# A change to a kernel

A Trainium2 kernel in raw Bass. Each change is traced through the code before it is run; then its result is given, and at the end why.

## The inputs

From the reference program:

~~~python
kernel_name = 'mk_flamingo_gated_d1_seqx_r8_ae7b15'
~~~

The reference program's inputs, by name, type and shape:

~~~text
x: float32 [8, 256, 256]
ctx_1024: float32 [8, 1601, 128]
g_xattn: float32 [1]
g_ffn: float32 [1]
L0_xattn_Wq: float32 [256, 2048]
L0_xattn_Wk: float32 [128, 2048]
L0_xattn_Wv: float32 [128, 2048]
L0_xattn_Wo: float32 [2048, 256]
L0_xattn_gq: float32 [128]
L0_xattn_gk: float32 [128]
L0_ffn_router_w: float32 [8, 256]
L0_ffn_gate_up_proj: float32 [8, 256, 1024]
L0_ffn_down_proj: float32 [8, 512, 256]
L0_ffn_shared_gate_w: float32 [256, 512]
L0_ffn_shared_up_w: float32 [256, 512]
L0_ffn_shared_down_w: float32 [512, 256]
~~~

## The kernel

This version passes the check below. Parts that the changes do not touch are left out, as marked.

~~~python
from contextlib import ExitStack
import concourse.bass as bass
from concourse import mybir
F32 = mybir.dt.float32
F16 = mybir.dt.float16
BF16 = mybir.dt.bfloat16
I32 = mybir.dt.int32
ALU = mybir.AluOpType
ACT = mybir.ActivationFunctionType
X = mybir.AxisListType.X
ds = bass.ds
P = 128
EPS = 1e-5
LN_P_SCALE = 6.931471805599453
P_SCALE = 1024.0
RSQRT_MAGIC = 1597463007
NEG = -3.0e38
class Chain:
    def __init__(self, eng, sem, base=0, carrier=None):
        self.eng, self.sem, self.base, self.n, self.carrier = eng, sem, base, 0, carrier
    def __call__(self, ins):
        self.n += 1
        ins.then_inc(self.sem, 1)
        self.eng.wait_ge(self.sem, self.base + self.n)
        if self.carrier is not None:
            self.eng.sem_inc(self.carrier, 1)
def among_first(t, n):
    return type(t) is int and t < n
def flamingo_layer(nc, x, ctx, g_xattn, g_ffn, Wq, Wk, Wv, Wo, gq, gk,
                   router_w, gate_up, down, sh_gate, sh_up, sh_down, out):
    B, SQ, DM = x.shape
    KV, DC = ctx.shape[1], ctx.shape[2]
    D = gq.shape[0]
    H = Wq.shape[1] // D
    QT, KT = SQ // P, DM // P
    NT = B * QT
    FT = KV // P
    LAST = KV - FT * P
    NKT = FT + 1
    NG = (NKT + 1) // 2
    INNER = H * D
    E, _, F2 = gate_up.shape
    FF = F2 // 2
    FTT = FF // P
    WC = KT * F2 + FTT * DM
    HG = H // 2
    NS = NT + E - 1
    LOGITS_AFTER, RANKS_AFTER = 1, 3
    FIRST = 10
    assert DC == P and D == P and SQ == 256 and H % 2 == 0
    CH = [(0, 401), (401, 400), (801, 400), (1201, 400)]
    assert CH[-1][0] + CH[-1][1] == KV
    KPAD = NKT * P
    CTX_SPLIT = {9: (P, slice(0, FT // 2)), 11: (P, slice(FT // 2, FT)), 13: (LAST, slice(FT, FT + 1))}
    AHEAD = 4
    RK_ROWS = {6: 0, 7: 1, 8: 2, 9: 3}
    PE_STEPS = "S4 S5 V S6 S7 D0 D1 D2 N0 D3 D4 D5 N1 D6 D7 D8 N2 D9 D10 D11 N3 D12"
    DVE_STEPS = "T0 O T1 L T2 T3 M0 T4 A T5 T6 T7 M1"
    PE_LAST = "V P0 P1 P2 P3 Q"
    ACT_LAST = "P0 P1 P2 P3 Q"
    DVE_LAST = "O L A P0 P1 P2 P3 Q"
    PE_END = "V G0 G1 G2 G3 G4 G5 G6"
    ACT_END = "G0 G1 G2 G3 G4 G5 G6"
    DVE_END = "O L A G0 G1 G2 G3 G4 G5 G6"
    KROWS = [P] * FT + [LAST]
    top = ExitStack()
    with top:
        def sem(name):
            return top.enter_context(nc.semaphore(name))
        def sb(name, shape, dt, stack=top):
            return stack.enter_context(nc.sbuf_tensor(name, shape, dt))
        x_all = sb("x_all", [P, NT, DM], F32)
        ident = sb("ident", [P, P], F32)
        before = sb("before", [P, P], BF16)
        ones_b = sb("ones_b", [P, P], BF16)
        OWN = 7
        NO = -(-NS // OWN) * OWN
        iota_s = sb("iota_s", [P, NO], F32)
        rev_e = sb("rev_e", [P, E], F32)
        upto = sb("upto", [P, E, E], F32)
        lnr = sb("lnr", [P, 3, NT], F32)
        lnx = sb("lnx", [P, 3, NT], F32)
        one_col = sb("one_col", [P, 2 * HG - 1], F32)
        gates = sb("gates", [P, 4], F32)
        g1 = sb("g1", [P, 1], F32)
        gcol = sb("gcol", [P, 3], F32)
        ssc = sb("ssc", [P, 3, NKT * H], F32)
        stats = sb("stats", [P, NT, 6], F32)
        mv = sb("mv", [P, NT, 2], F32)
        rs3 = sb("rs3", [P, 3, QT * HG], F32)
        rs_rows = sb("rs_rows", [HG, SQ], F32)
        rq = sb("rq", [P, QT, H], F32)
        nrq = sb("nrq", [P, QT, H], F32)
        mx4 = sb("mx4", [P, QT, 4], F32)
        mx = sb("mx", [P, QT], F32)
        nbias = sb("nbias", [P, QT], F32)
        psum_p = sb("psum_p", [P, 2, QT], F32)
        rden = sb("rden", [P, QT], F32)
        att = ExitStack()
        wq_hi = sb("wq_hi", [P, KT, INNER], F16, att)
        wq_lo = sb("wq_lo", [P, KT, INNER], F16, att)
        wk_hi = sb("wk_hi", [P, INNER], F16, att)
        wk_lo = sb("wk_lo", [P, INNER], F16, att)
        wkt_hi = sb("wkt_hi", [P, H, P], F16, att)
        wkt_lo = sb("wkt_lo", [P, H, P], F16, att)
        xnt_hi = sb("xnt_hi", [P, KT * SQ], F16, att)
        xnt_lo = sb("xnt_lo", [P, KT * SQ], F16, att)
        xn = sb("xn", [P, QT, DM], F32, att)
        q_hi = sb("q_hi", [P, 4, SQ], F16, att)
        q_lo = sb("q_lo", [P, 4, SQ], F16, att)
        q_sq = sb("q_sq", [P, 4, SQ], F32, att)
        k_sq = sb("k_sq", [P, 4, 512], F32, att)
        rkt = k_sq[0:H, :, :].rearrange("p g d -> p (g d)")[:, 0:KV]
        vo_hi = sb("vo_hi", [P, H, DM], F16, att)
        vo_lo = sb("vo_lo", [P, H, DM], F16, att)
        ctx_f = sb("ctx_f", [P, NKT, P], F32, att)
        ctx_hi = sb("ctx_hi", [P, NKT, P], F16, att)
        ctx_lo = sb("ctx_lo", [P, NKT, P], F16, att)
        ctxt_hi = sb("ctxt_hi", [P, KV], F16, att)
        ctxt_lo = sb("ctxt_lo", [P, KV], F16, att)
        w_f = sb("w_f", [P, FF], F32, att)
        w_16 = sb("w_16", [P, 2, FF], F16, att)
        SP = [[sb(f"sp{u}{t}", [P, KV], F32, att) for t in range(QT)] for u in range(2)]
        RK = [sb(f"rk_bcast{u}", [P, KV], F32, att) for u in range(2)]
        pq_hi = [sb(f"pq_hi{t}", [P, KPAD], F16, att) for t in range(QT)]
        pq_lo = [sb(f"pq_lo{t}", [P, KPAD], F16, att) for t in range(QT)]
        pt_hi = sb("pt_hi", [P, 2, QT, NKT, P], F16, att)
        pt_lo = sb("pt_lo", [P, 2, QT, NKT, P], F16, att)
        qp_hi = sb("qp_hi", [P, H, SQ], F16, att)
        qp_lo = sb("qp_lo", [P, H, SQ], F16, att)
        ot_hi = sb("ot_hi", [P, SQ], F16, att)
        ot_lo = sb("ot_lo", [P, SQ], F16, att)
        zeros = pt_hi[:, 1, 0, :, :].rearrange("p t k -> p (t k)").bitcast(F32)[:, 0:DM]
        ssk = ssc[:, 0, :].rearrange("p (t h) -> p t h", h=H)
        att.close()
        ffn = ExitStack()
        wsh = sb("wsh", [P, 2, WC], F16, ffn)
        rw_in = sb("rw_in", [P, DM], F32, ffn)
        rw = rw_in[0:E, :]
        xt_hi = sb("xt_hi", [P, NT, KT, P], F16, ffn)
        xt_lo = sb("xt_lo", [P, NT, KT, P], F16, ffn)
        xn2 = sb("xn2", [P, NT, DM], F32, ffn)
        rwt_hi = sb("rwt_hi", [P, KT, E], F16, ffn)
        rwt_lo = sb("rwt_lo", [P, KT, E], F16, ffn)
        ys_in = sb("ys_in", [P, NT, DM], F32, ffn)
        xs_in = sb("xs_in", [P, 4, DM], F32, ffn)
        w16 = sb("w16", [P, E, 2, WC], F16, ffn)
        w_hi, w_lo = w16[:, :, 0, :], w16[:, :, 1, :]
        silu = sb("silu", [P, 2, FF], F32, ffn)
        hmid = sb("hmid", [P, 2, FF], F32, ffn)
        ht_hi = sb("ht_hi", [P, 2, FTT, P], F16, ffn)
        ht_lo = sb("ht_lo", [P, 2, FTT, P], F16, ffn)
        xs_hi = sb("xs_hi", [P, 2, KT, P], F16, ffn)
        xs_lo = sb("xs_lo", [P, 2, KT, P], F16, ffn)
        ys_out = sb("ys_out", [P, 2, DM], F32, ffn)
        logit = sb("logit", [P, NT, E], F32, ffn)
        smax = sb("smax", [P, 4, NT], F32, ffn)
        eqs = sb("eqs", [P, NT, E], F32, ffn)
        onehot = sb("onehot", [P, NT, E], F32, ffn)
        onehot_b = sb("onehot_b", [P, NT, E], BF16, ffn)
        slot = sb("slot", [P, NT, E], F32, ffn)
        ecol = sb("ecol", [P, 4, E], F32, ffn)
        esum = sb("esum", [P, E, E], F32, ffn)
        etile = sb("etile", [P, E], I32, ffn)
        pos = sb("pos", [P, NT], F32, ffn)
        pos_i = sb("pos_i", [P, NT], I32, ffn)
        owner = sb("owner", [P, NO], F32, ffn)
        owners = sb("owners", [P, NO // OWN], F32, ffn)
        owners_i = sb("owners_i", [P, NO // OWN], I32, ffn)
        ffn.close()
        rk_dram = nc.dram_tensor("keys_inverse_norms", [H, KV], F32).ap()
        w16_dram = nc.dram_tensor("split_weights", [(E + 1) * P, 2 * WC], F16).ap()
        CHUNK = FF
        CHUNKS = WC // CHUNK
        EB = (E - 1).bit_length()
        xs_dram = nc.dram_tensor("sorted_tokens", [NS * P, DM], F32).ap()
        ys_dram = nc.dram_tensor("sorted_outputs", [NS * P, DM], F32).ap()
        bank = [top.enter_context(nc.psum_tensor(f"bank{i}", [P, 512], F32)) for i in range(8)]
        S_BANK, V_BANK = bank[0:4], bank[7]
        O_PS = [bank[6][:, u * SQ:(u + 1) * SQ] for u in range(2)]
        X_BANK = bank[7]
        logit_ps = X_BANK[:, KT * E:(KT + NT) * E]
        rank_ps = X_BANK[:, (KT + NT) * E:(KT + 3 * NT) * E]
        ld = {n: sem("ld_" + n) for n in ("x", "small", "wk", "wv", "wo", "wq")}
        c_done = sem("consts_done")
        w_split, wk_t, wk_ts, wv_t, wv_ts, vo_ps, vo_s = map(sem, (
            "wsplit", "wkt_ps", "wkt_split", "wvt_ps", "wvt_copied", "vo_ps", "vo_split"))
        setup_chain, ln_stats, ln_aggr = map(sem, ("setup_chain", "ln_stats", "ln_aggr"))
        ctx_ld, ctx_free, xn_ready = map(sem, ("ctx_ld", "ctx_free", "xn_ready"))
        tp_ps, tp_hi, tp_lo = map(sem, ("tp_ps", "tp_hi", "tp_lo"))
        kn_ps, kn_sq, kn_sum = map(sem, ("kn_ps", "kn_sq", "kn_sum"))
        q_ps, q_hi_s, q_lo_s, qp_ps, qp_hi_s, qp_lo_s, rq_ps = map(sem, (
            "q_ps", "q_hi_s", "q_lo_s", "qp_ps", "qp_hi_s", "qp_lo_s", "rq_ps"))
        rk_ready, rkt_tp, rk_stored, rq_ready = map(sem, ("rk_ready", "rkt_tp", "rk_stored", "rq_ready"))
        rk_ld = [sem("rk_loaded0"), sem("rk_loaded1")]
        prep_chain, max_chain, den_chain, ctx_split = map(sem, (
            "prep_chain", "max_chain", "den_chain", "ctx_hi_done"))
        s_sc, s_scd, s_nb, s_exp, s_hi, s_lo0, s_lo1, s_pv, s_oh, s_ol, s_vo, s_acc = map(sem, (
            "score_ps", "score_used", "bias_ready", "exp_done", "p_hi_done", "p_lo0_done",
            "p_lo1_done", "pv_done", "ot_hi_done", "ot_lo_done", "vo_done", "head_added"))
        pt_ld = [[sem(f"pt_landed{u}{t}") for t in range(QT)] for u in range(2)]
        f_small, f_w0, f_w1, f_xn, f_tp, f_thi, f_tlo, f_rt, f_rtc, f_lg, f_lgc, f_sel, f_sel2 = map(sem, (
            "f_small", "f_w0", "f_w1", "f_xn", "f_tp", "f_thi", "f_tlo", "f_rt", "f_rtc", "f_lg",
            "f_lgc", "f_sel", "f_sel2"))
        f_g, f_gu, f_silu, f_h, f_ht, f_hhi, f_hlo, f_y, f_acc, f_chain = map(sem, (
            "f_g", "f_gu", "f_silu", "f_h", "f_ht", "f_hhi", "f_hlo", "f_y", "f_acc", "f_chain"))
        f_xld = [sem(f"f_xs_loaded{n}") for n in range(4)]
        f_yst = [sem("f_ys_stored0"), sem("f_ys_stored1")]
        f_gat = [sem(f"f_gathered{n}") for n in range(4)]
        f_onehot, f_rank, f_pos, f_owner, f_xr, f_zero, f_scat, f_xsp, f_xsh, f_xsl, f_done = map(
            sem, ("f_onehot", "f_rank", "f_pos", "f_owner", "f_xr", "f_zero", "f_scattered", "f_xs_ps",
                  "f_xs_hi", "f_xs_lo", "f_done"))
        st = sem("stored")
        w_loaded, w_chain, w_stored = map(sem, ("w_loaded", "w_chain", "w_stored"))
        paced_dve, paced_pe, paced_pool, paced_sp = (sem("paced_" + e) for e in ("dve", "pe", "pool", "sp"))
        w_hi_s, gate_s, q_sq_s, rkt_c, ctx_lo_s = map(sem, ("w_hi_done", "gate_tanh", "q_squared", "rkt_copied", "ctx_lo_done"))
        rk_guess, rq_guess, rq_sum, rq_t, pool_chain, xt_ps, xt_hi_s, xt_lo_s, wk_th = map(sem, (
            "rk_guess", "rq_guess", "rq_sum", "rq_transposed", "pool_chain", "xt_ps", "xt_hi_s", "xt_lo_s", "wkt_hi_done"))
        PREP_STEPS = 2 + 2 * 2
        POOL_STEPS = 12 + 2 * (12 + 1)
        NEWTON = 3
        ln_chain = sem("ln_chain")
        gcol_s, vo_h = sem("gcol_ready"), sem("vo_hi_done")
        block = top.enter_context(nc.Block())
        stage_wk = [SP[0][0][:, 0:1024], SP[0][1][:, 0:1024]]
        stage_wv = [SP[1][0][:, 0:1024], SP[1][1][:, 0:1024]]
        stage_wo = [a[:, :, :].rearrange("p h q -> p (h q)").bitcast(F32) for a in (qp_hi, qp_lo)]
        wvt = RK
        four = lambda h: slice((h % 8) * P, (h % 8 + 4) * P)
        def splits3(pe, ps, lhs, rhs, start=True, stop=True):
            pe.matmul(ps, lhs[0], rhs[0], start=start, stop=False)
            pe.matmul(ps, lhs[0], rhs[1], start=False, stop=False)
            return pe.matmul(ps, lhs[1], rhs[0], start=False, stop=stop)
        def rsqrt(dve, chain, v, y, t):
            chain(dve.tensor_scalar(t.bitcast(I32), v.bitcast(I32), 1, None, ALU.logical_shift_right))
            chain(dve.tensor_scalar(y.bitcast(I32), t.bitcast(I32), -1.0, float(RSQRT_MAGIC), ALU.mult, ALU.add))
            for _ in range(NEWTON):
                chain(dve.tensor_tensor(t, y, y, ALU.mult))
                chain(dve.scalar_tensor_tensor(out=t, in0=t, scalar=-0.5, in1=v, op0=ALU.mult, op1=ALU.mult))
                chain(dve.scalar_tensor_tensor(out=y, in0=t, scalar=1.5, in1=y, op0=ALU.add, op1=ALU.mult))
        def guess(dve, chain, v, y, t):
            chain(dve.tensor_scalar(t.bitcast(I32), v.bitcast(I32), 1, None, ALU.logical_shift_right))
            return dve.tensor_scalar(y.bitcast(I32), t.bitcast(I32), -1.0, float(RSQRT_MAGIC), ALU.mult, ALU.add)
        def newton(pool, chain, v, y, t):
            for _ in range(NEWTON):
                chain(pool.tensor_tensor(t, y, y, ALU.mult))
                chain(pool.tensor_tensor(t, t, v, ALU.mult))
                chain(pool.tensor_scalar(t, t, -0.5, 1.5, ALU.mult, ALU.add))
                chain(pool.tensor_tensor(y, y, t, ALU.mult))
        CONSTS = 12 + 2 * QT
        @block.sync
        def _(sp):
            def load_ctx(b):
                sp.dma_start(ctx_f[:, 0:FT, :], ctx[ds(b, 1), 0:FT * P, :].rearrange("a (t p) c -> p (a t) c", p=P)
                             ).then_inc(ctx_ld, 16)
                sp.dma_start(ctx_f[0:LAST, FT, :], ctx[ds(b, 1), FT * P:KV, :].rearrange("a p c -> p (a c)")
                             ).then_inc(ctx_ld, 16)
# ... lines 258 to 283 left out
            def load_rk(b, h, u):
                sp.wait_ge(s_scd, (b * H if among_first(h, 2) else b * H + h - 1) * 8 + 16)
                sp.dma_start(RK[u][:, :], rk_dram[ds(h, 1), :].broadcast_to([P, KV])).then_inc(rk_ld[u], 16)
# ... lines 287 to 326 left out
            def tile_io(j, u, more=True):
                if more:
                    sp.wait_ge(f_xsp, j + 1)
                    sp.dma_start(xs_in[:, u, :], xs_dram[ds((j + 4) * P, P), :]).then_inc(f_xld[u], 16)
                sp.wait_ge(f_acc, FIRST + j + 2)
                sp.dma_start(ys_dram[ds(j * P, P), :], ys_out[:, u % 2, :]).then_inc(f_yst[u % 2], 16)
# ... lines 333 to 343 left out
        def _(pool):
# ... lines 345 to 373 left out
            for i in range(4):
                k, cols = i // 2, slice(i % 2 * 1024, (i % 2 + 1) * 1024)
                pool.wait_ge(w_hi_s, i + 3)
                pool.tensor_tensor(wq_lo[:, k, cols], (stage_wk + stage_wv)[i], wq_hi[:, k, cols], ALU.subtract
                                   ).then_inc(w_split, 1)
            assert KT * F2 % CHUNK == 0 and CHUNK % DM == 0 and CHUNKS % 2 == 0 and 2 * CHUNKS <= H and E == B
            def load_weights(gate, up, down_w, c, n):
                k, half = c // 2, c % 2
# ... lines 382 to 404 left out
            def p_lo0(n, u):
                pool.wait_ge(s_hi, 2 * n + 1)
                pool.sem_inc(paced_pool, 1)
                pool.tensor_tensor(pq_lo[0][:, 0:KV], SP[u][0][:, :], pq_hi[0][:, 0:KV], ALU.subtract).then_inc(s_lo0, 1)
            def batch(b, last=False):
                chain = Chain(pool, pool_chain, b * POOL_STEPS, carrier=paced_pool)
                v, y, w = ssc[:, 0, :], ssc[:, 1, :], ssc[:, 2, :]
                pool.wait_ge(rk_guess, b + 1)
                pool.sem_inc(paced_pool, 1)
                newton(pool, chain, v, y, w)
                pool.sem_inc(rk_ready, 1)
                v, y, w = rs3[:, 0, :], rs3[:, 1, :], rs3[:, 2, :]
                for g in range(2):
                    heads = slice(g * HG, (g + 1) * HG)
                    pool.wait_ge(rq_guess, 2 * b + g + 1)
                    pool.sem_inc(paced_pool, 1)
                    newton(pool, chain, v, y, w)
                    y2 = y.rearrange("p (t h) -> p t h", t=QT)
                    chain(pool.tensor_scalar(rq[:, :, heads], y2, float(D) ** -0.5, None, ALU.mult))
                    pool.tensor_scalar(nrq[:, :, heads], y2, -float(D) ** -0.5, None, ALU.mult).then_inc(rq_ready, 1)
                assert chain.n == POOL_STEPS, chain.n
                w = gate_up[ds(b, 1)]
                parts = [(b, w[:, :, 0:FF], w[:, :, FF:F2], down[ds(b, 1)])]
                if last:
                    parts.append((E, sh_gate, sh_up, sh_down))
                for i, (e, gate, up, down_w) in enumerate(parts):
                    for c in range(CHUNKS):
                        n = (b + i) * CHUNKS + c
                        load_weights(gate, up, down_w, c, n)
                        p_lo0(b * H + i * CHUNKS + c, c % 2)
                        split_weights(e, c, n)
                with pool.Fori(len(parts) * CHUNKS // 2, H // 2) as j:
                    for u in range(2):
                        p_lo0(b * H + 2 * j + u, u)
# ... lines 439 to 454 left out
        def _(pe):
# ... lines 456 to 502 left out
            def key_tile(b, t, r):
                for g in range(4):
                    pe.wait_ge(kn_sq, (b * NKT + t) * 4 + g + 1)
                    cols = ds(t * P, r)
                    splits3(pe, bank[g][0:r, :], (ctxt_hi[:, cols], ctxt_lo[:, cols]),
                            (wk_hi[:, g * 512:(g + 1) * 512], wk_lo[:, g * 512:(g + 1) * 512])).then_inc(kn_ps, 1)
            def keys(b, last_pv=None, last_vo=None):
                pe.wait_ge(tp_lo, b * 4 + 4)
                pe.sem_inc(paced_pe, 1)
                key_tile(b, 0, P)
                if last_pv is not None:
                    last_pv()
                key_tile(b, 1, P)
                if last_vo is not None:
                    last_vo()
                with pe.Fori(2, FT) as t:
                    key_tile(b, t, P)
                key_tile(b, FT, LAST)
# ... lines 521 to 523 left out
            def router_t():
                pe.wait_ge(f_small, 16)
                for k in range(KT):
                    m = pe.transpose(bank[2][:, k * E:(k + 1) * E], rw[:, k * P:(k + 1) * P], ident[0:E, 0:E])
                m.then_inc(f_rt, 1)
# ... lines 529 to 539 left out
            def batch(b, last=False):
# ... lines 541 to 549 left out
                def q_sums(h):
                    pe.wait_ge(q_sq_s, b * H + h + 1)
                    pe.sem_inc(paced_pe, 1)
                    if h == HG:
                        pe.wait_ge(rq_sum, 2 * b + 1)
                    pe.matmul(bank[6][0:HG, 0:SQ], one_col[:, HG - 1 - h % HG:2 * HG - 1 - h % HG], q_sq[:, h % 4, :],
                              start=(h % HG == 0), stop=(h % HG == HG - 1)).then_inc(rq_ps, 1)
                def q_sums_t(g, ps):
                    pe.wait_ge(rq_sum, 2 * b + g + 1)
                    pe.sem_inc(paced_pe, 1)
                    for t in range(QT):
                        m = pe.transpose(ps[:, t * HG:(t + 1) * HG], rs_rows[:, t * P:(t + 1) * P], ident[0:HG, 0:HG])
                    m.then_inc(rq_t, 1)
                def qp_mm(h, u):
                    pe.wait_ge(q_lo_s, b * H + h + 5)
                    pe.wait_ge(qp_lo_s, b * H + h + 1)
                    if h == HG + 1:
                        q_sums_t(0, bank[5][:, SQ:])
                    splits3(pe, bank[4 + u % 2][:, 0:SQ], (wkt_hi[:, ds(h, 1), :], wkt_lo[:, ds(h, 1), :]),
                            (q_hi[:, u, :], q_lo[:, u, :])).then_inc(qp_ps, 1)
# ... lines 570 to 600 left out
                def score(h, k):
                    n8 = (b * H + h) * 8
                    t, (c0, cn) = k // 4, CH[k % 4]
                    pe.wait_ge(s_scd, n8 + k + 13)
                    q0 = (qp_hi[:, ds(h, 1), t * P:(t + 1) * P], qp_lo[:, ds(h, 1), t * P:(t + 1) * P])
                    splits3(pe, S_BANK[k % 4][:, 0:cn], q0,
                            (ctxt_hi[:, c0:c0 + cn], ctxt_lo[:, c0:c0 + cn])).then_inc(s_sc, 1)
# ... lines 608 to 620 left out
                def vo(h):
# ... lines 622 to 628 left out
                    m.then_inc(s_vo, 1)
                def head(h, u, more=True, v=True, steps=PE_STEPS):
                    for step in steps.split():
                        kind, i = step[0], int(step[1:] or 0)
                        if kind == "S":
                            score(h + 1, i)
                        elif kind == "N" and more:
                            score(h + 2, i)
                        elif kind == "D":
                            pv(h, u, i)
                        elif kind == "V" and v:
                            vo(h - 1)
                        elif kind == "P":
                            ctx_t(b + 1, i)
                        elif kind == "Q":
                            tokens_t(b + 1)
                        elif kind == "G":
                            token_t(i, bank[i % 2])
                def last_pv():
                    for t in range(NKT):
                        pv(H - 1, 1, t)
# ... lines 650 to 687 left out
            def weights(kind, t, cols):
                if kind == "shared":
                    return wsh[:, 0, cols], wsh[:, 1, cols]
                return w_hi[:, ds(t, 1), cols], w_lo[:, ds(t, 1), cols]
            def owners_of_tiles():
                pe.wait_ge(f_owner, 1)
                packed = [pe.value_load(owners_i[0:1, i:i + 1], min_val=0, max_val=(1 << OWN * EB) - 1)
                          for i in range(NO // OWN)]
                return [((packed[t // OWN] >> EB * (t % OWN)) & (E - 1)) for t in range(NS)]
# ... lines 697 to 710 left out
            def mid_t(i, u):
                pe.wait_ge(f_h, i + 3)
                pe.wait_ge(f_hlo, i + 1)
                for f in range(FTT):
                    m = pe.transpose(bank[4 + u][:, f * P:(f + 1) * P], hmid[:, u, f * P:(f + 1) * P], ident[:, :])
                m.then_inc(f_ht, 1)
# ... lines 717 to 724 left out
            def sorted_t(t, n, u):
                pe.wait_ge(f_xld[u], 16 * n + 16)
                pe.wait_ge(f_xsl, t + 1)
                for k in range(KT):
                    m = pe.transpose(bank[7][:, k * P:(k + 1) * P], xs_in[:, u, k * P:(k + 1) * P], ident[:, :])
                m.then_inc(f_xsp, 1)
# ... lines 731 to 778 left out
        def _(act):
# ... lines 780 to 801 left out
            def tokens_hi(b):
                act.wait_ge(xt_ps, b + 1)
                act.activation(xnt_hi[:, :], bank[5][:, :], ACT.Copy).then_inc(xt_hi_s, 1)
# ... lines 805 to 807 left out
            def ctx_t_hi(b, c):
                c1 = min(KV, (c + 1) * 512)
                act.wait_ge(tp_ps, b * 4 + c + 1)
                act.activation(ctxt_hi[:, c * 512:c1], bank[c][:, 0:c1 - c * 512], ACT.Copy).then_inc(tp_hi, 1)
            def keys(b, last_ot=None):
                def squares(t, r):
                    for g in range(4):
                        i = (b * NKT + t) * 4 + g
                        act.wait_ge(kn_sum, i + 1)
                        act.wait_ge(kn_ps, i + 1)
                        act.activation(k_sq[0:r, g, :], bank[g][0:r, :], ACT.Square).then_inc(kn_sq, 1)
                squares(0, P)
                if last_ot is not None:
                    last_ot()
                with act.Fori(1, FT) as t:
                    squares(t, P)
                squares(FT, LAST)
# ... lines 825 to 827 left out
            def token_hi(g, ps):
                act.wait_ge(f_tp, g + 1)
                act.activation(xt_hi[:, 2 * g:2 * g + 2, :, :].rearrange("p a k q -> p (a k q)"), ps[:, :], ACT.Copy
                               ).then_inc(f_thi, 1)
            def batch(b, last=False):
                def q_evac(h, u):
                    act.wait_ge(rq_ps, b * H + h + 1)
                    act.wait_ge(q_ps, b * H + h + 1)
                    act.activation(q_sq[:, u, :], bank[u][:, 0:SQ], ACT.Square).then_inc(q_sq_s, 1)
                    act.activation(q_hi[:, u, :], bank[u][:, 0:SQ], ACT.Copy).then_inc(q_hi_s, 1)
                def qp_evac(h, u):
                    act.wait_ge(qp_ps, b * H + h + 1)
                    act.activation(qp_hi[:, ds(h, 1), :], bank[4 + u % 2][:, 0:SQ], ACT.Copy).then_inc(qp_hi_s, 1)
                def rk_copy(c):
                    c1 = min(KV, (c + 1) * 512)
                    act.wait_ge(rkt_tp, 4 * b + c + 1)
                    act.activation(rkt[:, c * 512:c1], bank[7][0:H, 0:c1 - c * 512], ACT.Copy).then_inc(rkt_c, 1)
# ... lines 845 to 857 left out
                def exps(h, u, q):
                    act.wait_ge(rq_ready, 2 * b + (1 if among_first(h, 1) else 2))
                    act.wait_ge(s_nb, (b * H + h) * 2 + q + 1)
                    act.activation(SP[u][q][:, :], SP[u][q][:, :], ACT.Exp, bias=nbias[:, q:q + 1],
                                   scale=rq[:, q, ds(h, 1)], accum_out=psum_p[:, u, q:q + 1]).then_inc(s_exp, 1)
                def p_hi(h, u, q):
                    n = b * H + h
                    act.wait_ge(pt_ld[1 - u][q], 16 * (n + u) + 32)
                    act.wait_ge(s_exp, 2 * n + q + 3)
                    act.activation(pq_hi[q][:, 0:KV], SP[u][q][:, :], ACT.Copy).then_inc(s_hi, 1)
                def ot_hi_of(h, u):
                    n = b * H + h
                    act.wait_ge(s_pv, n + 3)
                    act.wait_ge(s_vo, n + 1)
                    act.activation(ot_hi[:, :], O_PS[u], ACT.Copy, scale=1.0 / P_SCALE).then_inc(s_oh, 1)
                def probabilities(h, u):
                    for q in range(QT):
                        exps(h, u, q)
                        p_hi(h, u, q)
                def head(h, u):
                    probabilities(h + 1, 1 - u)
                    ot_hi_of(h, u)
# ... lines 880 to 886 left out
                for step in (ACT_END if last else ACT_LAST).split():
                    kind, i = step[0], int(step[1:] or 0)
                    if kind == "P":
                        ctx_t_hi(b + 1, i)
                    elif kind == "Q":
                        tokens_hi(b + 1)
                    elif kind == "G":
                        token_hi(i, bank[i % 2])
                if last:
# ... lines 896 to 901 left out
            def silu_of(i, u):
                act.wait_ge(f_g, i + 1)
                act.wait_ge(f_h, i + 1)
                act.activation(silu[:, u, :], bank[u][:, :], ACT.Silu).then_inc(f_silu, 1)
            def h_hi(i, u):
                act.wait_ge(f_ht, i + 1)
                act.wait_ge(f_y, i + 1)
                act.activation(ht_hi[:, u, :, :].rearrange("p f q -> p (f q)"), bank[4 + u][:, :], ACT.Copy
                               ).then_inc(f_hhi, 1)
            def sorted_hi(t, u):
                act.wait_ge(f_xsp, t + 1)
                if not among_first(t, 2):
                    act.wait_ge(f_gu, FIRST + t - 1)
                act.activation(xs_hi[:, u, :, :].rearrange("p k q -> p (k q)"), bank[7][:, 0:DM], ACT.Copy
                               ).then_inc(f_xsh, 1)
            def y_out(i, t, n, u):
                act.wait_ge(f_y, i + 3)
                if not among_first(n, 1):
                    act.wait_ge(f_yst[u], 16 * n)
                act.activation(ys_out[:, u, :], bank[6][:, 0:DM], ACT.Copy).then_inc(f_acc, 1)
            def scale_tokens(first, last):
                act.wait_ge(f_sel2, 1)
                for t in range(first, last):
                    act.activation(xn2[:, t, :], xn2[:, t, :], ACT.Copy, scale=smax[:, 1, t:t + 1]).then_inc(f_xr, 1)
            def routing(t):
                if t == 0:
                    token_hi(NT // 2 - 1, X_BANK)
                elif t == 2:
                    act.wait_ge(f_lgc, 1)
                    act.activation(smax[:, 1, :], smax[:, 0, :], ACT.Exp, scale=-1.0).then_inc(f_sel, 1)
                elif t == 3:
                    scale_tokens(0, NT // 2)
                elif t == 4:
                    scale_tokens(NT // 2, NT)
            def tile(kind, i, t, n, u, more, more2):
                if more:
                    silu_of(i + 1, 1 - u)
                h_hi(i, u)
                if kind == "routed":
                    if more2:
                        sorted_hi(t + 2, u)
                    y_out(i, t, n, u)
# ... lines 944 to 963 left out
        def _(dve):
# ... lines 965 to 979 left out
            dve.wait_ge(ld["x"], 16)
            for t in range(NT):
                dve.bn_stats(stats[:, t, :], x_all[:, t, :]).then_inc(ln_stats, 1)
            for t in range(NT):
                dve.wait_ge(ln_stats, t + 1)
                dve.bn_aggr(mv[:, t, :], stats[:, t, :]).then_inc(ln_aggr, 1)
            dve.wait_ge(ln_aggr, NT)
            v, y, w = (lnx[:, i, :] for i in range(3))
            setup(dve.tensor_scalar(v, mv[:, :, 1], EPS, None, ALU.add))
            rsqrt(dve, setup, v, y, w)
            for h in range(0, H, 2):
                flat = lambda a: a[:, h:h + 2, :].rearrange("p h m -> p (h m)")
                dve.wait_ge(vo_h, h // 2 + 1)
                dve.tensor_tensor(flat(vo_lo), bank[4 + h % 4][:, :], flat(vo_hi), ALU.subtract).then_inc(vo_s, 1)
            def tokens_norm(b):
                for t in range(QT):
                    one = ds(b * QT + t, 1)
                    dve.tensor_scalar(xn[:, t, :], x_all[:, one, :], mv[:, one, 0:1], lnx[:, 1, one],
                                      ALU.subtract, ALU.mult).then_inc(xn_ready, 1)
            def tokens_lo(b):
                dve.wait_ge(xt_hi_s, b + 1)
                dve.tensor_tensor(xnt_lo[:, :], bank[5][:, :], xnt_hi[:, :], ALU.subtract).then_inc(xt_lo_s, 1)
            tokens_norm(0)
            tokens_lo(0)
            dve.wait_ge(gate_s, 1)
            setup(dve.tensor_scalar(g1[:, :], gates[:, 2:3], P_SCALE, None, ALU.mult))
            def ctx_t_lo(b, c):
                c1 = min(KV, (c + 1) * 512)
                dve.wait_ge(tp_hi, b * 4 + c + 1)
                dve.tensor_tensor(ctxt_lo[:, c * 512:c1], bank[c][:, 0:c1 - c * 512], ctxt_hi[:, c * 512:c1],
                                  ALU.subtract).then_inc(tp_lo, 1)
            def keys(b, last_ot=None, last_add=None):
                def key_sums(t, r):
                    for g in range(4):
                        i = (b * NKT + t) * 4 + g
                        dve.wait_ge(kn_sq, i + 5)
                        dve.tensor_reduce(ssk[0:r, ds(t, 1), g * 4:(g + 1) * 4], k_sq[0:r, g, :].rearrange(
                            "p (h d) -> p h d", h=4), X, ALU.add).then_inc(kn_sum, 1)
                key_sums(0, P)
                if last_ot is not None:
                    last_ot()
                key_sums(1, P)
                if last_add is not None:
                    last_add()
                with dve.Fori(2, FT) as t:
                    key_sums(t, P)
                key_sums(FT, LAST)
                chain = Chain(dve, prep_chain, b * PREP_STEPS)
                dve.wait_ge(kn_sum, (b + 1) * NKT * 4 + 4)
                v, y, w = ssc[:, 0, :], ssc[:, 1, :], ssc[:, 2, :]
                chain(dve.tensor_scalar(v, v, 1.0 / D, EPS, ALU.mult, ALU.add))
                guess(dve, chain, v, y, w).then_inc(rk_guess, 1)
            def ln_stat(tiles):
                for t in tiles:
                    dve.bn_stats(stats[:, t, :], x_all[:, t, :]).then_inc(ln_stats, 1)
            def ln_aggregate(tiles):
                for t in tiles:
                    dve.wait_ge(ln_stats, NT + t + 1)
                    dve.bn_aggr(mv[:, t, :], stats[:, t, :]).then_inc(ln_aggr, 1)
            for c in range(4):
                ctx_t_lo(0, c)
            keys(0)
            to_norm = Chain(dve, ln_chain)
            def token_rsqrt(first, last):
                v, y, w = (lnr[:, i, first:last] for i in range(3))
                to_norm(dve.tensor_scalar(v, mv[:, first:last, 1], EPS, None, ALU.add))
                rsqrt(dve, to_norm, v, y, w)
            def token_norm(t):
                one = ds(t, 1)
                dve.tensor_scalar(xn2[:, one, :], x_all[:, one, :], mv[:, one, 0:1], lnr[:, 1, one],
                                  ALU.subtract, ALU.mult).then_inc(f_xn, 1)
            def token_lo(g, ps):
                flat = lambda a: a[:, 2 * g:2 * g + 2, :, :].rearrange("p a k q -> p (a k q)")
                dve.wait_ge(f_thi, g + 1)
                dve.tensor_tensor(flat(xt_lo), ps[:, :], flat(xt_hi), ALU.subtract).then_inc(f_tlo, 1)
            def router_split():
                dve.wait_ge(f_rt, 1)
                to_norm(dve.tensor_copy(rwt_hi[:, :, :].rearrange("p k e -> p (k e)"), bank[2][:, 0:KT * E]))
                dve.tensor_tensor(rwt_lo[:, :, :].rearrange("p k e -> p (k e)"), bank[2][:, 0:KT * E],
                                  rwt_hi[:, :, :].rearrange("p k e -> p (k e)"), ALU.subtract).then_inc(f_rtc, 1)
            def batch(b, last=False):
                chain = Chain(dve, prep_chain, b * PREP_STEPS + 2)
                def q_sums_rows(g):
                    dve.wait_ge(rq_ps, b * H + (g + 1) * HG + 4)
                    dve.tensor_scalar(rs_rows[:, :], bank[6][0:HG, 0:SQ], 1.0 / D, EPS, ALU.mult, ALU.add
                                      ).then_inc(rq_sum, 1)
                def q_sums_guess(g, ps):
                    dve.wait_ge(rq_t, 2 * b + g + 1)
                    if g:
                        dve.wait_ge(rq_ready, 2 * b + g)
                    dve.sem_inc(paced_dve, 1)
                    v, y, w = rs3[:, 0, :], rs3[:, 1, :], rs3[:, 2, :]
                    chain(dve.tensor_copy(v, ps[:, 0:QT * HG]))
                    guess(dve, chain, v, y, w).then_inc(rq_guess, 1)
                def q_rest(h, u):
                    dve.wait_ge(q_hi_s, b * H + h + 1)
                    dve.tensor_tensor(q_lo[:, u, :], bank[u][:, 0:SQ], q_hi[:, u, :], ALU.subtract).then_inc(q_lo_s, 1)
                def qp_rest(h, u):
                    dve.wait_ge(qp_hi_s, b * H + h + 1)
                    dve.tensor_tensor(qp_lo[:, ds(h, 1), :], bank[4 + u % 2][:, 0:SQ], qp_hi[:, ds(h, 1), :], ALU.subtract
                                      ).then_inc(qp_lo_s, 1)
                q_rest(0, 0)
                q_rest(1, 1)
                with dve.Fori(0, 2) as j:
                    for u in range(4):
                        q_rest(4 * j + u + 2, (u + 2) % 4)
                        qp_rest(4 * j + u, u)
                for h in range(8, H):
                    if h == HG:
                        q_sums_rows(0)
                    if h + 2 < H:
                        q_rest(h + 2, (h + 2) % 4)
                    if h == HG + 1:
                        dve.wait_ge(qp_hi_s, b * H + h + 1)
                        q_sums_guess(0, bank[5][:, SQ:])
                    qp_rest(h, h % 4)
                    if h in CTX_SPLIT:
                        r, w = CTX_SPLIT[h]
                        dve.wait_ge(ctx_split, b * 3 + list(CTX_SPLIT).index(h) + 1)
                        dve.tensor_tensor(ctx_lo[0:r, w, :], ctx_f[0:r, w, :], ctx_hi[0:r, w, :], ALU.subtract
                                          ).then_inc(ctx_lo_s, 1)
                    if last:
                        ln_stat(range(2 * (h - 8), min(2 * (h - 7), NT - QT)))
                if last:
                    ln_aggregate(range(NT - QT))
                    dve.wait_ge(ln_aggr, 2 * NT - QT)
                    token_rsqrt(0, NT - QT)
                dve.wait_ge(ctx_lo_s, b * 3 + 3)
                dve.sem_inc(ctx_free, 1)
                def scaled(h, u, k):
                    n, q, (c0, cn) = b * H + h, k // 4, CH[k % 4]
                    if k == 0:
                        dve.wait_ge(rk_ld[u], 8 * (n - u) + 16)
                        if not among_first(h, 2):
                            dve.wait_ge(s_lo0, n - 1)
                    if k == 4:
                        dve.wait_ge(s_lo1, n + 1)
                    dve.wait_ge(s_sc, 8 * n + k + 1)
                    dve.sem_inc(paced_dve, 1)
                    dve.tensor_tensor_reduce(SP[u][q][:, c0:c0 + cn], S_BANK[k % 4][:, 0:cn],
                                             RK[u][:, c0:c0 + cn], 1.0, NEG, ALU.mult, ALU.max,
                                             mx4[:, q, k % 4:k % 4 + 1]).then_inc(s_scd, 1)
                q_sums_rows(1)
                scaled(0, 0, 0)
                scaled(0, 0, 1)
                q_sums_guess(1, bank[6])
                assert chain.n + 2 == PREP_STEPS, chain.n
                def bias(h, q):
                    n = b * H + h
                    dve.wait_ge(s_scd, 8 * n + 4 * q + 4 + 16)
                    dve.wait_ge(s_exp, 2 * n + q + 1)
                    dve.tensor_reduce(mx[:, q:q + 1], mx4[:, q, :], X, ALU.max).then_inc(max_chain, 1)
                    dve.wait_ge(rq_ready, 2 * b + (1 if among_first(h, 1) else 2))
                    dve.wait_ge(max_chain, 2 * n + q + 1)
                    dve.tensor_scalar(nbias[:, q:q + 1], mx[:, q:q + 1], nrq[:, q, ds(h, 1)], LN_P_SCALE,
                                      ALU.mult, ALU.add).then_inc(s_nb, 1)
                def p_lo1(h, u):
                    n = b * H + h
                    dve.wait_ge(s_hi, 2 * n + 2)
                    dve.tensor_tensor(pq_lo[1][:, 0:KV], SP[u][1][:, :], pq_hi[1][:, 0:KV], ALU.subtract).then_inc(s_lo1, 1)
                def ot_rest(h, u):
                    n = b * H + h
                    dve.wait_ge(s_oh, n + 1)
                    dve.scalar_tensor_tensor(out=ot_lo[:, :], in0=O_PS[u], scalar=1.0 / P_SCALE,
                                             in1=ot_hi[:, :], op0=ALU.mult, op1=ALU.subtract).then_inc(s_ol, 1)
                    dve.wait_ge(s_acc, n + 1)
                    dve.reciprocal(rden[:, :], psum_p[:, u, :]).then_inc(den_chain, 1)
                    dve.wait_ge(den_chain, 2 * n + 1)
                    dve.tensor_scalar(rden[:, :], rden[:, :], g1[:, 0:1], None, ALU.mult).then_inc(den_chain, 1)
                def add_head(h):
                    n = b * H + h
                    dve.wait_ge(den_chain, 2 * n + 2)
                    dve.wait_ge(s_vo, n + 2)
                    for q in range(QT):
                        xt = x_all[:, ds(b * QT + q, 1), :]
                        m = dve.scalar_tensor_tensor(out=xt, in0=V_BANK[:, q * DM:(q + 1) * DM],
                                                     scalar=rden[:, q:q + 1], in1=xt, op0=ALU.mult, op1=ALU.add)
                    m.then_inc(s_acc, 1)
                def head(h, u, add=True, steps=DVE_STEPS):
                    for step in steps.split():
                        kind, i = step[0], int(step[1:] or 0)
                        if kind == "T":
                            scaled(h + 1, 1 - u, i)
                        elif kind == "M":
                            bias(h + 1, i)
                        elif kind == "L":
                            p_lo1(h, u)
                        elif kind == "O" and add:
                            ot_rest(h - 1, 1 - u)
                        elif kind == "A" and add:
                            add_head(h - 1)
                        elif kind == "P":
                            ctx_t_lo(b + 1, i)
                        elif kind == "Q":
                            tokens_lo(b + 1)
                        elif kind == "G":
                            if i == 0:
                                router_split()
                            token_lo(i, bank[i % 2])
                for k in range(2, 8):
                    scaled(0, 0, k)
                    if k % 4 == 3:
                        bias(0, k // 4)
                if not last:
                    dve.wait_ge(xt_ps, b + 1)
                    tokens_norm(b + 1)
                head(0, 0, add=False)
                if last:
                    token_norm(0)
                    token_norm(1)
                with dve.Fori(0, H // 2 - 2) as j:
                    head(2 * j + 1, 1)
                    if last:
                        token_norm(2 * j + 2)
                    head(2 * j + 2, 0)
                    if last:
                        token_norm(2 * j + 3)
                head(H - 3, 1)
                head(H - 2, 0)
                head(H - 1, 1, steps=DVE_END if last else DVE_LAST)
                if last:
                    ot_rest(H - 1, 1)
                    add_head(H - 1)
                else:
                    keys(b + 1, lambda: ot_rest(H - 1, 1), lambda: add_head(H - 1))
            with dve.Fori(0, B - 1) as b:
                batch(b)
            batch(B - 1, last=True)
            chain = Chain(dve, f_chain)
            def last_tokens():
                dve.wait_ge(s_acc, B * H + 1)
                ln_stat(range(NT - QT, NT))
                ln_aggregate(range(NT - QT, NT))
                dve.wait_ge(ln_aggr, 2 * NT)
                token_rsqrt(NT - QT, NT)
                for t in range(NT - QT, NT):
                    token_norm(t)
            def choose():
                dve.wait_ge(f_lg, 1)
                per_tile = lambda a: a.rearrange("p (t a) -> p t a", a=1).broadcast_to([P, NT, E])
                chain(dve.tensor_copy(logit[:, :, :].rearrange("p t e -> p (t e)"), logit_ps))
                chain(dve.tensor_reduce(smax[:, 0, :], logit[:, :, :], X, ALU.max))
                dve.sem_inc(f_lgc, 1)
                chain(dve.tensor_tensor(eqs[:, :, :], logit[:, :, :], per_tile(smax[:, 0, :]), ALU.is_equal))
                chain(dve.tensor_tensor(eqs[:, :, :], eqs[:, :, :],
                                        rev_e[:, :].rearrange("p (a e) -> p a e", a=1).broadcast_to([P, NT, E]), ALU.mult))
                chain(dve.tensor_reduce(smax[:, 2, :], eqs[:, :, :], X, ALU.max))
                chain(dve.tensor_tensor(onehot[:, :, :], eqs[:, :, :], per_tile(smax[:, 2, :]), ALU.is_equal))
                dve.tensor_copy(onehot_b[:, :, :], onehot[:, :, :]).then_inc(f_onehot, 1)
            def token_scores():
                dve.wait_ge(f_sel, 1)
                chain(dve.tensor_scalar(smax[:, 1, :], smax[:, 1, :], 1.0, None, ALU.add))
                dve.reciprocal(smax[:, 1, :], smax[:, 1, :]).then_inc(f_sel2, 1)
            def expert_tiles():
                dve.wait_ge(f_rank, 1)
                chain(dve.tensor_reduce(ecol[:, 0, :], rank_ps[:, NT * E:2 * NT * E].rearrange("p (t e) -> p e t", e=E),
                                        X, ALU.add))
                chain(dve.tensor_scalar(etile[:, :], ecol[:, 0, :], float(P - 1), None, ALU.add))
                chain(dve.tensor_scalar(etile[:, :], etile[:, :], P.bit_length() - 1, None, ALU.logical_shift_right))
                chain(dve.tensor_copy(ecol[:, 1, :], etile[:, :]))
                chain(dve.tensor_tensor(esum[:, :, :], upto[:, :, :],
                                        ecol[:, 1, :].rearrange("p (a e) -> p a e", a=1).broadcast_to([P, E, E]), ALU.mult))
                chain(dve.tensor_reduce(ecol[:, 2, :], esum[:, :, :], X, ALU.add))
                chain(dve.tensor_tensor(ecol[:, 3, :], ecol[:, 2, :], ecol[:, 1, :], ALU.subtract))
                chain(dve.tensor_scalar(ecol[:, 3, :], ecol[:, 3, :], float(P), None, ALU.mult))
            def token_slots():
                chain(dve.tensor_tensor(slot[:, :, :], rank_ps[:, 0:NT * E].rearrange("p (t e) -> p t e", e=E),
                                        ecol[:, 3, :].rearrange("p (a e) -> p a e", a=1).broadcast_to([P, NT, E]), ALU.add))
                chain(dve.tensor_tensor(slot[:, :, :], slot[:, :, :], onehot[:, :, :], ALU.mult))
                chain(dve.tensor_reduce(pos[:, :], slot[:, :, :], X, ALU.add))
                dve.tensor_copy(pos_i[:, :], pos[:, :]).then_inc(f_pos, 1)
            def tile_owners():
                chain(dve.tensor_scalar(owner[:, :], iota_s[:, :], ecol[:, 2, 0:1], None, ALU.is_ge))
                for e in range(1, E - 1):
                    chain(dve.scalar_tensor_tensor(out=owner[:, :], in0=iota_s[:, :], scalar=ecol[:, 2, e:e + 1],
                                                   in1=owner[:, :], op0=ALU.is_ge, op1=ALU.add))
                o = owner[:, :].rearrange("p (i n) -> p i n", n=OWN)
                chain(dve.tensor_copy(owners[:, :], o[:, :, OWN - 1]))
                for n in reversed(range(OWN - 1)):
                    chain(dve.scalar_tensor_tensor(out=owners[:, :], in0=owners[:, :], scalar=float(1 << EB),
                                                   in1=o[:, :, n], op0=ALU.mult, op1=ALU.add))
                dve.tensor_copy(owners_i[:, :], owners[:, :]).then_inc(f_owner, 1)
            def routing(t):
                if t == 0:
                    token_lo(NT // 2 - 1, X_BANK)
                elif t == LOGITS_AFTER:
                    choose()
                elif t == 2:
                    token_scores()
                elif t == RANKS_AFTER:
                    expert_tiles()
                    token_slots()
                elif t == RANKS_AFTER + 1:
                    tile_owners()
            def add_routed(t):
                if t % 4 == 0:
                    dve.wait_ge(f_gat[t // 4], 4 * 16)
                if t < FIRST:
                    dve.wait_ge(f_acc, t + 2)
                else:
                    dve.wait_ge(f_acc, t + NS + 2)
                dve.scalar_tensor_tensor(out=x_all[:, t, :], in0=ys_in[:, t, :], scalar=gates[:, 3:4],
                                         in1=x_all[:, t, :], op0=ALU.mult, op1=ALU.add).then_inc(f_done, 1)
            def mid(i, u):
                dve.wait_ge(f_gu, i + 1)
                dve.wait_ge(f_silu, i + 3)
                dve.tensor_tensor(hmid[:, u, :], bank[2 + u][:, :], silu[:, u, :], ALU.mult).then_inc(f_h, 1)
            def h_lo(i, u):
                dve.wait_ge(f_hhi, i + 1)
                dve.tensor_tensor(ht_lo[:, u, :, :].rearrange("p f q -> p (f q)"), bank[4 + u][:, :],
                                  ht_hi[:, u, :, :].rearrange("p f q -> p (f q)"), ALU.subtract).then_inc(f_hlo, 1)
            def add_shared(i, t):
                xt = x_all[:, ds(t, 1), :]
                dve.wait_ge(f_y, i + 3)
                dve.scalar_tensor_tensor(out=xt, in0=bank[6][:, 0:DM], scalar=gates[:, 3:4], in1=xt,
                                         op0=ALU.mult, op1=ALU.add).then_inc(f_acc, 1)
            def sorted_lo(t, u):
                dve.wait_ge(f_xsh, t + 1)
                dve.tensor_tensor(xs_lo[:, u, :, :].rearrange("p k q -> p (k q)"), bank[7][:, 0:DM],
                                  xs_hi[:, u, :, :].rearrange("p k q -> p (k q)"), ALU.subtract).then_inc(f_xsl, 1)
            def tile(kind, i, t, u, more, more2):
                h_lo(i, u)
                if more:
                    mid(i + 1, 1 - u)
                if kind == "routed" and more2:
                    sorted_lo(t + 2, u)
                if kind == "shared":
                    add_shared(i, t)
            def experts(kind, count, first, i0, p0):
                if kind == "routed":
                    sorted_lo(0, 0)
                    sorted_lo(1, 1)
                if kind == "shared" and first == 0:
                    last_tokens()
                mid(i0, p0)
                if kind == "shared":
                    for t in range(count):
                        tile(kind, i0 + t, first + t, (t + p0) % 2, t + 1 < count, t + 2 < count)
                        if first == 0:
                            routing(t)
                        elif t >= count - 2:
                            for n in range(4 * (t + 2 - count), 4 * (t + 3 - count)):
                                add_routed(n)
                else:
                    full = (count - 2) // 2
                    with dve.Fori(0, full) as j:
                        for n in range(2):
                            tile(kind, 2 * j + n + i0, 2 * j + n + first, (n + p0) % 2, True, True)
                    for t in range(2 * full, count):
                        tile(kind, i0 + t, first + t, (t + p0) % 2, t + 1 < count, t + 2 < count)
            experts("shared", FIRST, 0, 0, 0)
            experts("routed", NS, 0, FIRST, FIRST % 2)
            experts("shared", NT - FIRST, FIRST, FIRST + NS, (FIRST + NS) % 2)
            for t in range(8, NT):
                add_routed(t)
_INS = ['x', 'ctx_1024', 'g_xattn', 'g_ffn', 'L0_xattn_Wq', 'L0_xattn_Wk', 'L0_xattn_Wv', 'L0_xattn_Wo',
        'L0_xattn_gq', 'L0_xattn_gk', 'L0_ffn_router_w', 'L0_ffn_gate_up_proj', 'L0_ffn_down_proj',
        'L0_ffn_shared_gate_w', 'L0_ffn_shared_up_w', 'L0_ffn_shared_down_w']
_OUTS = [((8, 256, 256), 'float32')]
def kernel(**inputs):
    import numpy as _np
    import concourse.bacc as _bacc
    from concourse import mybir as _mybir
    from concourse.bass_utils import run_bass_kernel_spmd as _run
    nc = _bacc.Bacc("TRN2", target_bir_lowering=False, num_devices=1)
    arrays, args = {}, []
    for name in _INS:
        a = _np.ascontiguousarray(inputs[name])
        arrays[f"in_{name}_dram"] = a
        args.append(nc.dram_tensor(f"in_{name}_dram", a.shape, _mybir.dt.from_np(a.dtype), kind="ExternalInput").ap())
    for i, (shape, dtype) in enumerate(_OUTS):
        dt = _mybir.dt.from_np(_np.dtype(dtype))
        args.append(nc.dram_tensor(f"out_{i}_dram", shape, dt, kind="ExternalOutput").ap())
    flamingo_layer(nc, *args)
    r = _run(nc, [arrays], core_ids=[0])
    return r.results[0]["out_0_dram"]
~~~

## The check

Each version is built for the chip and then run in the instruction-level simulator with its race detector on. The run must end, and the outputs must be finite and agree with the reference within bounds. A version can fail by a data race, a semaphore race, a deadlock, NaN or inf, wrong values, a read of memory that it has not written, or a refusal by the build. The simulator fills memory that was never written with NaN and refuses most reads of bytes that still belong to an earlier tile.

## Change 1, to the kernel above

~~~diff
--- before.py
+++ after.py
@@ -54,14 +54,14 @@
     CTX_SPLIT = {9: (P, slice(0, FT // 2)), 11: (P, slice(FT // 2, FT)), 13: (LAST, slice(FT, FT + 1))}
     AHEAD = 4
     RK_ROWS = {6: 0, 7: 1, 8: 2, 9: 3}
-    PE_STEPS = "S4 S5 V S6 S7 D0 D1 D2 N0 D3 D4 D5 N1 D6 D7 D8 N2 D9 D10 D11 N3 D12"
-    DVE_STEPS = "T0 O T1 L T2 T3 M0 T4 A T5 T6 T7 M1"
+    PE_STEPS = "S4 S5 S6 V S7 D0 D1 D2 N0 D3 D4 D5 N1 D6 D7 D8 N2 D9 D10 D11 N3 D12"
+    DVE_STEPS = "L T0 R T1 T2 T3 M0 O T4 T5 A T6 T7 M1"
     PE_LAST = "V P0 P1 P2 P3 Q"
     ACT_LAST = "P0 P1 P2 P3 Q"
-    DVE_LAST = "O L A P0 P1 P2 P3 Q"
+    DVE_LAST = "L R O A P0 P1 P2 P3 Q"
     PE_END = "V G0 G1 G2 G3 G4 G5 G6"
     ACT_END = "G0 G1 G2 G3 G4 G5 G6"
-    DVE_END = "O L A G0 G1 G2 G3 G4 G5 G6"
+    DVE_END = "L R O A G0 G1 G2 G3 G4 G5 G6"
     KROWS = [P] * FT + [LAST]
     top = ExitStack()
     with top:
@@ -1142,6 +1142,8 @@
                     dve.wait_ge(s_oh, n + 1)
                     dve.scalar_tensor_tensor(out=ot_lo[:, :], in0=O_PS[u], scalar=1.0 / P_SCALE,
                                              in1=ot_hi[:, :], op0=ALU.mult, op1=ALU.subtract).then_inc(s_ol, 1)
+                def denominators(h, u):
+                    n = b * H + h
                     dve.wait_ge(s_acc, n + 1)
                     dve.reciprocal(rden[:, :], psum_p[:, u, :]).then_inc(den_chain, 1)
                     dve.wait_ge(den_chain, 2 * n + 1)
@@ -1164,6 +1166,8 @@
                             bias(h + 1, i)
                         elif kind == "L":
                             p_lo1(h, u)
+                        elif kind == "R" and add:
+                            denominators(h - 1, 1 - u)
                         elif kind == "O" and add:
                             ot_rest(h - 1, 1 - u)
                         elif kind == "A" and add:
@@ -1198,9 +1202,11 @@
                 head(H - 2, 0)
                 head(H - 1, 1, steps=DVE_END if last else DVE_LAST)
                 if last:
+                    denominators(H - 1, 1)
                     ot_rest(H - 1, 1)
                     add_head(H - 1)
                 else:
+                    denominators(H - 1, 1)
                     keys(b + 1, lambda: ot_rest(H - 1, 1), lambda: add_head(H - 1))
             with dve.Fori(0, B - 1) as b:
                 batch(b)
~~~

### Trace

1. The diff, in order.
 - `PE_STEPS`: `V` moves from after `S5` to after `S6`. Touches bank 7 (vo output), banks 0-3 (scores), `s_vo`, `s_sc`.
 - `DVE_STEPS`: `L` goes first, `O` moves after `M0`, `A` after `T5`, and a new step `R` sits after `T0`.
 - `DVE_LAST`, `DVE_END`: `L R O A` in place of `O L A`.
 - `ot_rest` is split. `denominators` takes the `s_acc` wait, the reciprocal of `psum_p` into `rden`, and the `g1` scaling, with `den_chain`.
 - `head` dispatches `R` to `denominators(h - 1, 1 - u)`.
 - Batch tail: `denominators(H-1, 1)` before the last `ot_rest` or before `keys`.
 Left out are PE's `vo` wait lines and `pv`, SP's transposing loads, and the starting increments; they are not guessed at.

2. Semaphore bases, from printed waits. `p_hi` waits `s_exp` at `2n+q+3` for its own exps, so the base is 2. `last_tokens` waits `s_acc` at `B*H+1`, so the base is 1 and add_head(n) brings it to n+2. `add_head` waits `s_vo` at n+2 for vo(n), so the base is 1. `s_scd` carries 16, since `bias` waits `8n+4q+4+16`. `s_hi` and `s_oh` start at 0.

3. Does `L` before `T0` close a cycle? `p_lo1(h)` waits `s_hi >= 2n+2`, which is p_hi(h,1). ACT runs probabilities(h) in its head(h-1), before `ot_hi_of(h-1)`. That needs `s_nb` from bias(h,1), which is `M1` of DVE head(h-1), and `pt_ld[1-u][1] >= 16*(n+u)+32`. For n=1, u=1 this is 64: base 32 plus 32 for head 0. For n=2, u=0 it is also 64: base 32 plus head 1. So it needs the landed transposes of head h-1, whose lo half came from `L` of head(h-1). The ACT instruction ahead, ot_hi(h-2), needs `s_vo >= n_{h-2}+1`, that is vo(h-3), which depends on `O` of DVE head(h-2). None of these printed waits needs T0, T1 or O of head(h).

4. Could SP hold the transposes behind a load that needs T0 or T1? The printed `load_rk` waits `s_scd` at multiples of 8 plus 16, so it always asks for a whole scored head. A wait for the whole of head h+1 would need T7, and the old order also placed `L` ahead of T2 to T7. Moving `L` ahead of only T0 and T1 cannot create that cycle from a `load_rk` wait. SP's remaining body is unseen.

5. DVE head(0, add=False): `L(0)`, T0, T1, T2, T3, M0, T4 and on. `L(0)` needs exps(0) and p_hi(0); bias(0,0) and bias(0,1) were issued in the preceding k loop. T4 for n=1 waits `s_lo1 >= 2`; scaled(0,0,4) waits 1 before any L in batch 0, so the base is at least 1 and L(0) makes it at least 2. R is skipped, as are O and A.

6. PE against DVE in a middle head, h=5. S4 is score(6,4) and waits `s_scd >= 48+17=65`, that is 16 plus 49 tiles, up to scaled(6,0), T0. S5 waits T1, S6 waits T2, then V, then S7 waits T3. V is vo(4), whose input `ot_lo` comes from O(4). DVE order: L5, T0, R4, T1, T2, T3, M0, O4, T4, T5, A4, T6, T7, M1. T0 to T3 read scores issued by N0 to N3 of PE head(4). M0 for n=6 waits `s_exp >= 13`, that is exps(5,0). O4 waits `s_oh >= 5`, which is ot_hi(4) after pv(4) in PE head(4). T4 and T5 need S4 and S5, both ahead of V. A4 needs V, which follows S6 (T2 done) and O4. T7 needs S7, behind V. Every edge points to something earlier, so no cycle.

7. Bank 6 collision: do O(h-1) and ot_hi(h-1) overlap pv(h), which shares the bank through `O_PS`? PE issues V after S6 and D0 after S7, so D0 still follows V. vo(h-1) consumes `ot_lo`; if V waits for it, as its data requires, O(h-1) has completed and the ACT read came before it. The exact wait is among the unseen lines, but the V-before-D relation is kept, in `PE_LAST` also.

8. Bank 7: may vo(h) overwrite what add_head(h-1) reads? A(h-1) is in DVE head(h), O(h) in head(h+1), as before. Now R(h) also waits `s_acc >= n+1`, add_head(h-1) complete, ahead of the O(h) that raises `s_ol`. The order is stronger than before. ScalarE and VectorE queues are strict FIFO per the Trainium skill's tensor-engine page, but the explicit wait serves here regardless.

9. `ot_lo` overwrite: O(h) must follow vo(h-1)'s read. A(h-1) waits `s_vo >= n_{h-1}+2`, vo(h-1), before O(h). Kept in `L R O A` followed by the tail `ot_rest(H-1)`.

10. `psum_p` read: `R` no longer follows the `s_oh` wait. Who orders it after exps(h-1)? bias(h,0) waits `s_exp >= 2h+1` and bias(h,1) waits `2h+2`; with base 2 the latter is exps(h-1,1). Both are in DVE head(h-1). The tail denominators(H-1) has no later bias, but L(H-1) waits `s_hi` of p_hi(H-1,1), and p_hi had waited `s_exp` at `2n+4`. Ordered by real waits, so the removed prefix was not needed.

11. `psum_p` overwrite: exps(h+1) reuses the slot of h-1. It waits `s_nb` from M0 of head(h), and R precedes M0, with its reciprocal finished through the wait `den_chain >= 2n+1`. At the batch edge, next batch's exps(0) reuses slot 0, read by R(H-2) earlier; exps(1) reuses slot 1, after the tail read.

12. `rden`: R(h-1) overwrites it while add_head(h-2) may read. `dve.wait_ge(s_acc, n + 1)` with n of h-1 is add_head(h-2). In head(1) of batch 0 it asks 1, the base. In head(1) of batch 1 it asks H+1, given by add_head(H-1) inside `keys`. At the tail, n=H-1 asks for add_head(H-2), the `A` of `DVE_LAST`. The two `den_chain` increments per head keep order: R(n), A(n), R(n+1), with A waiting 2n+2. A never sees a newer `rden`.

13. `x_all` between heads: A(h) reads what A(h-1) wrote. R(h) lies between and waits `s_acc`, so read-after-write on VectorE has a semaphore, which the Trainium skill's VectorE page says a DRAIN alone does not give.

14. Names and bindings: `denominators` defines its own `n` and takes h as a Fori expression, as `ot_rest` did. `int(step[1:] or 0)` accepts a bare `R`. The operands are unchanged. No leftover call expects `ot_rest` to fill `rden`: heads 0 to H-2 get R in heads 1 to H-1, and H-1 gets the tail call in both branches.

15. Weighing. The riskiest new access is the early `psum_p` read in `R`; it closes by `dve.wait_ge(s_exp, 2 * n + q + 1)` in `bias` and, for the last head, by L's `s_hi` wait. The remaining doubt is in unseen SP and `vo` lines. The forecast is that the run ends with correct values.

Verdict before the run: it passes the check (chance of passing: 90 in 100).

### Result

The version passed the check. It also gave the right result on a Trainium2 chip.

## Why change 1 passed

A near version failed with a data race:

~~~text
RaceCondition: Single-core race (core 0)
WRITE(psum_p) without proper synchronization with prior op READ(psum_p) which is DVE instruction #220, but this WRITE is only synchronized with DVE instructions through #218.
Prior Instruction I-9730 : DVE Reciprocal wait:S[head_added]>=R[DVE_tmp_9725] out=[dt.float32@rden_set:[[2, 128], [1, 2]]] in=[dt.float32@psum_p_set:[[4, 128], [1, 2]]]  update:S[den_chain]++1
[cut]
~~~

From that version to this one:

~~~diff
--- before.py
+++ after.py
@@ -56,11 +56,11 @@
     RK_ROWS = {6: 0, 7: 1, 8: 2, 9: 3}
     PE_STEPS = "S4 S5 S6 V S7 D0 D1 D2 N0 D3 D4 D5 N1 D6 D7 D8 N2 D9 D10 D11 N3 D12"
-    DVE_STEPS = "L T0 T1 T2 T3 M0 O T4 T5 A T6 T7 M1"
+    DVE_STEPS = "L T0 R T1 T2 T3 M0 O T4 T5 A T6 T7 M1"
     PE_LAST = "V P0 P1 P2 P3 Q"
     ACT_LAST = "P0 P1 P2 P3 Q"
-    DVE_LAST = "L O A P0 P1 P2 P3 Q"
+    DVE_LAST = "L R O A P0 P1 P2 P3 Q"
     PE_END = "V G0 G1 G2 G3 G4 G5 G6"
     ACT_END = "G0 G1 G2 G3 G4 G5 G6"
-    DVE_END = "L O A G0 G1 G2 G3 G4 G5 G6"
+    DVE_END = "L R O A G0 G1 G2 G3 G4 G5 G6"
     KROWS = [P] * FT + [LAST]
     top = ExitStack()
@@ -1143,4 +1143,6 @@
                     dve.scalar_tensor_tensor(out=ot_lo[:, :], in0=O_PS[u], scalar=1.0 / P_SCALE,
                                              in1=ot_hi[:, :], op0=ALU.mult, op1=ALU.subtract).then_inc(s_ol, 1)
+                def denominators(h, u):
+                    n = b * H + h
                     dve.wait_ge(s_acc, n + 1)
                     dve.reciprocal(rden[:, :], psum_p[:, u, :]).then_inc(den_chain, 1)
@@ -1165,4 +1167,6 @@
                         elif kind == "L":
                             p_lo1(h, u)
+                        elif kind == "R" and add:
+                            denominators(h - 1, 1 - u)
                         elif kind == "O" and add:
                             ot_rest(h - 1, 1 - u)
@@ -1199,7 +1203,9 @@
                 head(H - 1, 1, steps=DVE_END if last else DVE_LAST)
                 if last:
+                    denominators(H - 1, 1)
                     ot_rest(H - 1, 1)
                     add_head(H - 1)
                 else:
+                    denominators(H - 1, 1)
                     keys(b + 1, lambda: ot_rest(H - 1, 1), lambda: add_head(H - 1))
             with dve.Fori(0, B - 1) as b:
~~~

The easiest place to break is the reuse of a `psum_p` slot. `exps(h + 1)` writes `accum_out=psum_p[:, u, q:q + 1]` into the slot whose sums for head h-1 feed `dve.reciprocal(rden[:, :], psum_p[:, u, :])`. The only DVE progress that ACT waits for there is `act.wait_ge(s_nb, (b * H + h) * 2 + q + 1)`, raised by M0 and M1.

In the near version the reciprocal was inside `ot_rest`, and `"L T0 T1 T2 T3 M0 O T4 T5 A T6 T7 M1"` put O after M0. M0 could release the ACT write before the reciprocal had read. The message names a `psum_p` write against the DVE Reciprocal, #220, with the writer ordered only through #218. That #218 is M0's increment is likely, not printed.

The passing version moves the reciprocal into `denominators` and issues R between T0 and T1. `dve.wait_ge(den_chain, 2 * n + 1)` holds DVE until the reciprocal is complete, and M0 comes later. The kernel before the change was protected by O standing before M0, with the same wait inside it. The deciding rule comes from the message and the code: a write needs a wait that covers the earlier read, and an increment issued before that read does not.

The trace in hindsight. The forecast was right. Step 11 decided it: R precedes M0, and the `den_chain` wait shows the reciprocal finished before the slot is released. Step 15 ranks the early read in R as the riskiest access and closes it by the `s_exp` wait. The near run shows that the overwrite closed in step 11 was the exposed side.

Steps 4 and 7 leaned on left-out lines: SP's remaining body, and the `vo` wait on `ot_lo`. Step 3 cleared only the printed waits for the early `L`. The result settles that this schedule neither deadlocks nor races in the simulator, and the separate chip run gave the right values.

To carry over. When reordering steps on one engine, list every slot that another engine may overwrite after each step's increment, and check that the last read of that slot is complete before the increment that releases it.
